# A change to a kernel

A Trainium2 kernel in Tile. Each change is traced through the code before it is run; then its result is given, and at the end why.

## The inputs

From the reference program:

~~~python
kernel_name = 'mk_conv_attn_hybrid_d2_conv_nhwc384_2615e8'
~~~

The reference program's inputs, by name, type and shape:

~~~text
x: float32 [4, 32, 32, 384]
L0_conv_w_q: float32 [384, 384]
L0_conv_b_q: float32 [384]
L0_conv_w_off0: float32 [3, 3, 64, 384]
L0_conv_b_off0: float32 [384]
L0_conv_ln_g: float32 [384]
L0_conv_ln_b: float32 [384]
L0_conv_w_offp: float32 [64, 2]
L0_conv_w_k: float32 [384, 384]
L0_conv_b_k: float32 [384]
L0_conv_w_v: float32 [384, 384]
L0_conv_b_v: float32 [384]
L0_conv_w_out: float32 [384, 384]
L0_conv_b_out: float32 [384]
L0_conv_rpe: float32 [63, 63, 6]
L1_attn_qkv_w: float32 [384, 1152]
L1_attn_qkv_b: float32 [1152]
L1_attn_proj_w: float32 [384, 384]
L1_attn_proj_b: float32 [384]
L1_attn_lambda_k1: float32 [12, 32]
L1_attn_lambda_v1: float32 [12, 32]
L1_attn_lambda_k2: float32 [12, 32]
L1_attn_lambda_v2: float32 [12, 32]
L1_ffn_gate_w: float32 [384, 4]
L1_ffn_gate_b: float32 [4]
L1_ffn_w1: float32 [4, 384, 1536]
L1_ffn_b1: float32 [4, 1536]
L1_ffn_w2: float32 [4, 1536, 384]
L1_ffn_b2: float32 [4, 384]
~~~

## The kernel

This version passes the check below. Parts that the changes do not touch are left out, as marked.

~~~python
import math
from contextlib import ExitStack
import numpy as np
import concourse.bass as bass
import concourse.tile as tile
from concourse import mybir
from concourse.masks import make_identity
from concourse._compat import with_exitstack
F32 = mybir.dt.float32
I32 = mybir.dt.int32
AF = mybir.ActivationFunctionType
ALU = mybir.AluOpType
AX = mybir.AxisListType
PSUM = bass.MemoryType.PSUM
DRAM = bass.MemoryType.DRAM
P = 128
B, HI, WI, NC = 4, 32, 32, 384
N = HI * WI
NB = N // P
CK = NC // P
G, GC = 6, 64
WP = WI + 2
NPIX = (HI + 1) * WP
R_IN = 25
U_LO = 46
U_N = 96
F_N = 64
WIN = 33
WROWS = 17
# ... lines 30 to 35 stand in the diff
    return bass.AP(ap.tensor, ap.offset, dims)
@with_exitstack
def body(
    ctx: ExitStack,
    tc: tile.TileContext,
    x, w_q, b_q, w_off0, b_off0, ln_g, ln_b, w_offp, w_k, b_k, w_v, b_v, w_out, b_out, rpe,
    qkv_w, qkv_b, proj_w, proj_b, lam_k1, lam_v1, lam_k2, lam_v2,
    gate_w, gate_b, w1, b1, w2, b2,
    c_ref, c_base, c_up, c_gauss,
    out,
):
    nc = tc.nc
    ctx.enter_context(nc.allow_non_contiguous_dma(reason="images and small vectors"))
    dram = ctx.enter_context(tc.tile_pool(name="dram", bufs=1, space=DRAM))
    const = ctx.enter_context(tc.tile_pool(name="const", bufs=1))
    xpool = ctx.enter_context(tc.tile_pool(name="x", bufs=1))
    xs_in = x.rearrange("b h w c -> b (h w) c")
    xb = []
    for b in range(B):
        t = xpool.tile([P, NB, NC], F32, tag=f"x{b}", name=f"x{b}")
        nc.sync.dma_start(t, xs_in[b].rearrange("(k p) c -> p k c", p=P))
        xb.append(t)
    ident = const.tile([P, P], F32, tag="ident", name="ident")
    make_identity(nc, ident)
    ones = const.tile([P, P], F32, tag="ones", name="ones")
    nc.vector.memset(ones, 1.0)
    BK, BO, BQ, B1 = CK, 2 * CK, 3 * CK, 4 * CK
    NROW = B1 + E_N * HC
    cols = const.tile([P, NROW], F32, tag="cols", name="cols")
    bw = [const.tile([P, NB, G, 4], F32, tag=f"bw{b}", name=f"bw{b}") for b in range(B)]
    widx = [const.tile([P, NB, G, 2], I32, tag=f"widx{b}", name=f"widx{b}") for b in range(B)]
    q_d = [dram.tile([CK, P, N], F32, tag=f"q_d{b}", name=f"q_d{b}") for b in range(B)]
    k_d = [dram.tile([CK, P, N], F32, tag=f"k_d{b}", name=f"k_d{b}") for b in range(B)]
# ... lines 69 to 74 stand in the diff
        a = pool.tile(shape, F32, tag="rs_a", name=f"{name}_a")
        nc.vector.tensor_scalar(a, var, eps, None, ALU.add)
        r = pool.tile(shape, F32, tag="rs_r", name=f"{name}_r")
        nc.scalar.activation(r, a, AF.Sqrt)
        nc.vector.reciprocal(r, r)
        t = pool.tile(shape, F32, tag="rs_t", name=f"{name}_t")
        nc.vector.tensor_tensor(t, r, r, ALU.mult)
        nc.vector.tensor_tensor(t, t, a, ALU.mult)
        nc.vector.tensor_scalar(t, t, -0.5, 1.5, ALU.mult, ALU.add)
        nc.vector.tensor_tensor(r, r, t, ALU.mult)
        return r
    with tc.tile_pool(name="a_w", bufs=1) as aw, tc.tile_pool(name="a_1", bufs=1) as a1, tc.tile_pool(
        name="a_2", bufs=2
    ) as a2, tc.tile_pool(name="a_s", bufs=2) as asm, tc.tile_pool(
        name="a_mm", bufs=3, space=PSUM
    ) as pmm, tc.tile_pool(name="a_tr", bufs=2, space=PSUM) as ptr, tc.tile_pool(
        name="a_st", bufs=2, space=PSUM
    ) as pst:
        rows = aw.tile([NROW, P], F32, tag="rows", name="rows")
        for at, src, n in (
            (0, b_q, CK),
            (BK, b_k, CK),
            (BO, b_off0, CK),
            (BQ, qkv_b[0:NC], CK),
        ):
            nc.scalar.dma_start(rows[at : at + n, :], src.rearrange("(a p) -> a p", p=P))
        nc.scalar.dma_start(rows[B1:NROW, :], b1.rearrange("e (a p) -> (e a) p", p=P))
# ... lines 102 to 107 stand in the diff
        nc.gpsimd.memset(wc, 0.0)
        w_taps = w_off0.rearrange("i j c d -> c (i j) d")
        for g in range(G):
            r0 = (g % 2) * GC
            nc.sync.dma_start(
                wc[r0 : r0 + GC, :, g // 2, r0 : r0 + GC], w_taps[:, :, g * GC : (g + 1) * GC]
# ... lines 114 to 119 left out
        row_bcast(lng, ln_g)
        lnb = aw.tile([P, NC], F32, tag="lnb", name="lnb")
        row_bcast(lnb, ln_b)
        bv = aw.tile([P, NC], F32, tag="bv", name="bv")
        row_bcast(bv, b_v)
        wp = aw.tile([P, GC, 2], F32, tag="wp", name="wp")
        row_bcast(wp.rearrange("p c t -> p (c t)"), w_offp.rearrange("c t -> (c t)"))
        ref = aw.tile([P, NB, 2], F32, tag="ref", name="ref")
        nc.scalar.dma_start(ref, c_ref)
        base = aw.tile([P, 2, G], F32, tag="base", name="base")
        nc.scalar.dma_start(base, c_base)
# ... lines 131 to 143 left out
        nc.vector.tensor_scalar(uh, u1, 0.5, None, ALU.mult)
# ... lines 145 to 150 left out
        nc.vector.tensor_tensor(
            uv[:, :, K0 + 1 :, 1], uh[:, :, 0 : R_IN - 1], uh[:, :, 1:R_IN], ALU.add
        )
        tv = table.rearrange("(h f u) j -> h u f j", h=G, f=F_N)
        for h in range(G):
            row = u2[:, h, :]
            nc.gpsimd.dma_start(
                tv[h], bass.AP(row.tensor, row.offset, [list(row.ap[0]), [1, F_N], [1, WIN]])
# ... lines 159 to 163 left out
        for b in range(B):
            iv = image(b)
            for e in range(2):
                edge = 0 if e == 0 else HI
                nc.gpsimd.dma_start(iv[:, edge, :, e, :], bc(zero[:, :], 1, WP))
                y0 = 1 - e
                for side in (0, WP - 1):
                    nc.gpsimd.dma_start(iv[:, y0 : y0 + HI, side, e, :], bc(zero[:, :], 1, HI))
        def transposed(dst, src, name):
            for c in range(CK):
                pt = ptr.tile([P, 512], F32, tag="tr", name=f"pt_{name}_{c}")
                for k in range(4):
                    nc.tensor.transpose(
                        pt[:, k * P : (k + 1) * P], src[:, k, c * P : (c + 1) * P], ident
                    )
                if c % 2:
                    nc.scalar.copy(dst[:, c, :], pt)
                else:
                    nc.vector.tensor_copy(dst[:, c, :], pt)
        def front(b):
            xt = xb[b]
            inv = 1.0 / (N * (NC // 32))
            def group_mean(src, name):
                ps = pst.tile([P, 512], F32, tag="st", name=f"ps_{name}")
                for k in range(NB):
                    nc.tensor.matmul(
                        ps[:, :NC], ones, src(k), start=(k == 0), stop=(k == NB - 1)
                    )
                m = asm.tile([P, 32], F32, tag="gm", name=name)
                nc.vector.tensor_reduce(
                    m, ps[:, :NC].rearrange("p (g c) -> p g c", c=12), AX.X, ALU.add
                )
                nc.vector.tensor_scalar(m, m, inv, None, ALU.mult)
# ... lines 197 to 199 left out
            def of_group(m):
                return bc(bc(m[:, :], 1, NB), 3, 12)
# ... lines 202 to 204 left out
            nc.vector.tensor_tensor(by_group(xn), by_group(xt), of_group(m), ALU.subtract)
            sq = []
            for f in range(2):
                t = a2.tile([P, NB // 2, NC], F32, tag="half", bufs=1, name=f"sq{b}_{f}")
                nc.scalar.activation(t, xn[:, 4 * f : 4 * f + 4, :], AF.Square)
                sq.append(t)
            yield
            va = group_mean(lambda k: sq[k // 4][:, k % 4, :], f"gvar{b}")
            r = rstd_of(asm, va, 1e-5, [P, 32], f"grstd{b}")
            nc.vector.tensor_tensor(by_group(xn), by_group(xn), of_group(r), ALU.mult)
            yield
            xnT = a1.tile([P, CK, N], F32, tag="T", name=f"xnT{b}")
# ... lines 217 to 221 left out
            for c in range(CK):
                for f in range(2):
# ... lines 224 to 232 left out
                    nc.scalar.activation(
# ... lines 234 to 236 left out
                        bias=cols[:, c : c + 1],
                    )
                    qt = a2.tile([P, 512], F32, tag="kt", name=f"qt{b}_{c}_{f}")
                    nc.vector.tensor_scalar(qt, ps, cols[:, c : c + 1], None, ALU.add)
# ... lines 241 to 251 left out
            oT = a1.tile([P, CK, N], F32, tag="T", name=f"oT{b}")
            for c in range(CK):
                for f in range(2):
                    ps = pmm.tile([P, 512], F32, tag="mm", name=f"pso{b}_{c}_{f}")
                    for t in range(9):
                        dy, dx = divmod(t, 3)
# ... lines 258 to 264 left out
                    nc.scalar.activation(
# ... lines 266 to 268 left out
                        bias=cols[:, BO + c : BO + c + 1],
# ... lines 270 to 272 left out
            mv = asm.tile([P, NB, 2], F32, tag="mv", name=f"omv{b}")
            for k in range(NB):
                pt = ptr.tile([P, 512], F32, tag="tr", name=f"pt_o{b}_{k}")
# ... lines 276 to 280 left out
                st = asm.tile([P, 6], F32, tag="bn", name=f"obn{b}_{k}")
# ... lines 282 to 284 left out
        def tail(b):
            o, mv = normed[b]
# ... lines 287 to 296 left out
            for t in range(2):
                for f in range(2):
                    blocks = slice(4 * f, 4 * f + 4)
# ... lines 300 to 312 left out
            nc.vector.tensor_scalar(pos, off, HI / 2.0, None, ALU.mult)
            nc.vector.tensor_tensor(pos, pos, bc(ref[:, :, :], 2, G), ALU.add)
            def floor(dst, src, name):
                i = asm.tile([P, NB, G, 2], I32, tag="fl_i", name=f"{name}_i")
                nc.vector.tensor_copy(i, src)
                nc.vector.tensor_copy(dst, i)
                gt = asm.tile([P, NB, G, 2], F32, tag="fl_g", name=f"{name}_g")
                nc.vector.tensor_tensor(gt, dst, src, ALU.is_gt)
                nc.vector.tensor_tensor(dst, dst, gt, ALU.subtract)
            w = asm.tile([P, NB, G, 2], F32, tag="w", name=f"w{b}")
            nc.vector.tensor_scalar(w, pos, 0.5, None, ALU.add)
            fl = asm.tile([P, NB, G, 2], F32, tag="fl", name=f"fl{b}")
            floor(fl, w, f"fl{b}")
            nc.vector.tensor_scalar(fl, fl, 0.0, float(WP - 2), ALU.max, ALU.min)
            nc.vector.tensor_tensor(w, w, fl, ALU.subtract)
            nc.vector.tensor_scalar(w, w, 0.0, 1.0, ALU.max, ALU.min)
            ad = asm.tile([P, NB, G], F32, tag="ad", name=f"ad{b}")
            nc.vector.scalar_tensor_tensor(
                ad, fl[:, :, :, 1], float(WP), fl[:, :, :, 0], ALU.mult, ALU.add
            )
            nc.vector.tensor_tensor(ad, ad, bc(base[:, 0, :], 1, NB), ALU.add)
            pidx = asm.tile([P, NB, G], I32, tag="pidx", name=f"pidx{b}")
            nc.vector.tensor_copy(pidx, ad)
            s = asm.tile([P, NB, G, 2], F32, tag="s", name=f"s{b}")
            nc.vector.tensor_scalar(s, pos, -1.0, 1.0, ALU.mult, ALU.add)
            nc.vector.tensor_scalar(s, s, float(-U_LO), float(F_N - 1 - U_LO), ALU.max, ALU.min)
            fs = asm.tile([P, NB, G, 2], F32, tag="fs", name=f"fs{b}")
            floor(fs, s, f"fs{b}")
            nc.vector.tensor_tensor(s, s, fs, ALU.subtract)
            for t, at in ((1, 0), (0, 2)):
                nc.vector.tensor_scalar(bw[b][:, :, :, at], s[:, :, :, t], -1.0, 1.0, ALU.mult, ALU.add)
                nc.vector.tensor_copy(bw[b][:, :, :, at + 1], s[:, :, :, t])
            nc.vector.scalar_tensor_tensor(
                ad, fs[:, :, :, 0], float(U_N), fs[:, :, :, 1], ALU.mult, ALU.add
            )
            nc.vector.tensor_tensor(ad, ad, bc(base[:, 1, :], 1, NB), ALU.add)
            nc.vector.tensor_copy(widx[b][:, :, :, 0], ad)
            nc.vector.tensor_scalar(widx[b][:, :, :, 1], ad, 16.0, None, ALU.add)
            img_b = img[b][:, :]
            for f in range(2):
                xs = a2.tile([P, NB // 2, NC], F32, tag="xs", name=f"xs{b}_{f}")
                for k4 in range(4):
                    k = 4 * f + k4
                    ga = a2.tile([P, G, 2, 2 * GC], F32, tag="ga", name=f"ga{b}_{k}")
                    for g in range(G):
                        nc.gpsimd.indirect_dma_start(
                            out=ga[:, g].rearrange("p s c -> p (s c)"),
                            out_offset=None,
                            in_=img_b,
                            in_offset=bass.IndirectOffsetOnAxis(ap=pidx[:, k, g : g + 1], axis=0),
                        )
                    d = a2.tile([P, G, 2 * GC], F32, tag="d", name=f"d{b}_{k}")
                    nc.vector.tensor_tensor(d, ga[:, :, 1, :], ga[:, :, 0, :], ALU.subtract)
                    nc.vector.tensor_tensor(d, d, bc(w[:, k, :, 0], 2, 2 * GC), ALU.mult)
                    nc.vector.tensor_tensor(d, d, ga[:, :, 0, :], ALU.add)
                    xk = xs[:, k4, :].rearrange("p (g c) -> p g c", c=GC)
                    nc.vector.tensor_tensor(xk, d[:, :, GC:], d[:, :, :GC], ALU.subtract)
                    nc.vector.tensor_tensor(xk, xk, bc(w[:, k, :, 1], 2, GC), ALU.mult)
                    nc.vector.tensor_tensor(xk, xk, d[:, :, :GC], ALU.add)
# ... lines 372 to 374 left out
                for c in range(CK):
# ... lines 376 to 385 left out
                    nc.vector.tensor_scalar(
                        kt, ps, cols[:, BK + c : BK + c + 1], GC**-0.5, ALU.add, ALU.mult
                    )
                    nc.sync.dma_start(k_d[b][c][:, f * 512 : (f + 1) * 512], kt)
                for k4 in range(4):
# ... lines 391 to 401 left out
                    nc.vector.tensor_tensor(vt, ps[:, :NC], bv, ALU.add)
# ... lines 403 to 405 left out
        for b in range(B + 1):
            ahead = front(b) if b < B else iter(())
            behind = tail(b - 1) if b > 0 else iter(())
            left = True
            while left:
                left = False
                for part in (ahead, ahead, behind):
                    left = next(part, part) is not part or left
    cw_ctx = ExitStack()
    cw = cw_ctx.enter_context(tc.tile_pool(name="c_w", bufs=1))
# ... lines 416 to 420 left out
    row_bcast(bkv, qkv_b[NC : 3 * NC])
    bproj = cw.tile([P, NC], F32, tag="bproj", name="bproj")
    row_bcast(bproj, proj_b)
    gm = cw.tile([P, CK, P], F32, tag="gm", name="gm")
    nc.scalar.dma_start(gm, bc(c_gauss, 1, CK))
    lam = []
    for n, (lk, lv) in enumerate(((lam_k1, lam_v1), (lam_k2, lam_v2))):
        lt = []
        for src in (lk, lv):
            t = cw.tile([P, CK, D1], F32, tag=f"lam{len(lt)}", name=f"lam{n}_{len(lt)}")
            for c in range(CK):
                nc.scalar.dma_start(t[:, c, :], bc(src[4 * c : 4 * c + 4, :], 1, D1))
            lt.append(t)
        nc.vector.tensor_tensor(lt[0], lt[0], lt[1], ALU.mult)
        s = cw.tile([P, CK], F32, tag=f"lams{n}", name=f"lams{n}")
        nc.vector.tensor_reduce(s, lt[0], AX.X, ALU.add)
        nc.scalar.activation(s, s, AF.Exp)
        lam.append(s)
    lf = cw.tile([P, CK], F32, tag="lf", name="lf")
    nc.vector.tensor_tensor(lf, lam[0], lam[1], ALU.subtract)
    lam_init = 0.8 - 0.6 * math.exp(-0.3 * (2 - 1))
    nc.vector.tensor_scalar(lf, lf, lam_init, None, ALU.add)
    nc.vector.tensor_scalar(lf, lf, -1.0, 1.0, ALU.mult, ALU.add)
    nc.vector.tensor_tensor(gm, gm, bc(lf[:, :], 2, P), ALU.mult)
    with tc.tile_pool(name="b_w", bufs=1) as bwp, tc.tile_pool(name="b_qkv", bufs=2) as bq, tc.tile_pool(
        name="b_win", bufs=6
    ) as bwin, tc.tile_pool(name="b_t", bufs=2) as bt, tc.tile_pool(
        name="b_bias", bufs=16
    ) as bbias, tc.tile_pool(name="b_e", bufs=2) as be, tc.tile_pool(
        name="b_at", bufs=1
    ) as bat, tc.tile_pool(name="b_s", bufs=3) as bs, tc.tile_pool(
        name="b_ps", bufs=2, space=PSUM
    ) as bps, tc.tile_pool(name="b_pt", bufs=2, space=PSUM) as bpt, tc.tile_pool(
        name="b_po", bufs=1, space=PSUM
    ) as bpo:
        wo = bwp.tile([P, CK, NC], F32, tag="wo", name="wo")
        nc.scalar.dma_start(wo, w_out.rearrange("(a p) d -> p a d", p=P))
# ... lines 458 to 463 stand in the diff
        ao = {}
        attn = {}
        def load(b, c):
            q = bq.tile([P, N], F32, tag="q", name=f"q{b}_{c}")
            nc.sync.dma_start(q, q_d[b][c])
            k = bq.tile([P, N], F32, tag="k", name=f"k{b}_{c}")
# ... lines 470 to 475 left out
        def bias(u, nb):
            b, h, f = u
            win = bwin.tile([P, WROWS * WIN], F32, tag="win", name=f"win{b}_{h}_{f}_{nb}")
            nc.gpsimd.indirect_dma_start(
                out=win,
                out_offset=None,
                in_=table_ap,
                in_offset=bass.IndirectOffsetOnAxis(ap=widx[b][:, nb, h, f : f + 1], axis=0),
# ... lines 484 to 488 left out
            nc.vector.scalar_tensor_tensor(tf, win[:, WIN:], wt[1], tf, ALU.mult, ALU.add)
            o = bbias.tile([P, 16, WI], F32, tag="bias", name=f"bias{b}_{h}_{f}_{nb}")
            nc.scalar.activation(o, t[:, :, 0:WI], AF.Copy, scale=wt[2])
            nc.vector.scalar_tensor_tensor(o, t[:, :, 1:WIN], wt[3], o, ALU.mult, ALU.add)
            biases[u, nb] = o.rearrange("p y x -> p (y x)")
        def scores(u, mb):
# ... lines 495 to 498 left out
            ps = bps.tile([P, N], F32, tag="s", name=f"s{b}_{h}_{f}_{mb}")
            for n in range(2):
# ... lines 501 to 507 left out
                for j in range(4):
                    nb = 4 * n + j
                    nc.tensor.matmul(
                        ps[:, nb * P : (nb + 1) * P],
                        biases[u, nb][:, mb * P : (mb + 1) * P],
                        ident,
# ... lines 514 to 517 left out
        def softmax(u, mb, ps):
            nm = bs.tile([P, 1], F32, tag="nm", name="nm")
            nc.vector.tensor_reduce(nm, ps, AX.X, ALU.max, negate=True)
            e = be.tile([P, N], F32, tag="e", name="e")
            sm = bs.tile([P, 1], F32, tag="sm", name="sm")
            nc.scalar.activation(e, ps, AF.Exp, bias=nm, accum_out=sm)
            ri = bs.tile([P, 1], F32, tag="ri", name="ri")
            nc.vector.reciprocal(ri, sm)
            dg = bs.tile([P, P], F32, tag="dg", name="dg")
            nc.vector.tensor_scalar(dg, ident, ri, None, ALU.mult)
            return e, dg
        def transposed_weights(u, mb, e, dg):
            if mb == 0:
                attn[u] = bat.tile([P, NB, 512], F32, tag="at", name="at{}_{}_{}".format(*u))
            for n in range(2):
                pt = bpt.tile([P, 4, P], F32, tag="pt", name="pt")
                for j in range(4):
                    nb = 4 * n + j
                    nc.tensor.matmul(
                        pt[:, j, :], e[:, nb * P : (nb + 1) * P], dg, start=True, stop=True
                    )
                dst = attn[u][:, 4 * n : 4 * n + 4, mb * P : (mb + 1) * P]
                if n:
                    nc.scalar.copy(dst, pt)
                else:
                    nc.vector.tensor_copy(dst, pt)
        def values(u):
# ... lines 545 to 547 left out
            if b not in ao:
                ao[b] = bat.tile([P, CK, N], F32, tag="ao", name=f"ao{b}")
# ... lines 550 to 561 left out
        def project(b):
            for k in range(NB):
# ... lines 564 to 573 left out
                nc.vector.tensor_tensor(y, po[:, :NC], bo, ALU.add)
                nc.vector.tensor_tensor(xb[b][:, k, :], xb[b][:, k, :], y, ALU.add)
        load(0, 0)
        for nb in range(NB):
            bias(units[0], nb)
# ... lines 579 to 581 left out
        done = None
        for i, (n, mb) in enumerate(steps):
            u = units[n]
            if n + 1 < len(units):
                b2_, h2_, _ = units[n + 1]
                if mb == 0 and (b2_, h2_ // 2) not in pairs:
# ... lines 588 to 593 stand in the diff
                ps = scores(units[n2], mb2)
            if done is not None:
                values(done)
                if done[1:] == (G - 1, 1):
                    project(done[0])
                done = None
            transposed_weights(u, mb, e, dg)
            if mb == 3:
                done = u
# ... lines 603 to 615 stand in the diff
            st = small.tile([P, 6], F32, tag="bn", name=f"{name}bn{b}_{k}")
            nc.vector.bn_stats(st, xb[b][:, k, :])
            nc.vector.bn_aggr(mv[:, k, :], st)
        r = rstd_of(small, mv[:, :, 1], 1e-5, [P, NB], f"{name}r{b}")
        for k in range(NB):
            t = pool.tile([P, NC], F32, tag="ln", name=f"{name}{b}_{k}")
            nc.vector.tensor_scalar(
                t, xb[b][:, k, :], mv[:, k, 0:1], r[:, k : k + 1], ALU.subtract, ALU.mult
            )
            yield k, t
    with tc.tile_pool(name="c_1", bufs=1) as c1, tc.tile_pool(name="c_2", bufs=2) as c2, tc.tile_pool(
# ... lines 627 to 633 stand in the diff
                pt = ctr.tile([P, CK, P], F32, tag="tr", name=f"c_tr{b}_{k}")
                for c in range(CK):
                    nc.tensor.transpose(pt[:, c, :], t[:, c * P : (c + 1) * P], ident)
                nc.scalar.copy(xT[:, :, k * P : (k + 1) * P], pt)
            fm = c1.tile([P, NB, 2 * NC], F32, tag="fm", name=f"fm{b}")
            for k in range(NB):
                kv = c2.tile([P, 2 * NC], F32, tag="kv", name=f"kv{b}_{k}")
                for n in range(2):
                    ps = cmm.tile([P, 512], F32, tag="mm", name=f"c_kv{b}_{k}_{n}")
                    for cc in range(CK):
                        nc.tensor.matmul(
                            ps[:, :NC],
                            xT[:, cc, k * P : (k + 1) * P],
# ... lines 647 to 650 left out
                    nc.vector.tensor_tensor(
                        kv[:, n * NC : (n + 1) * NC], ps[:, :NC], bkv[:, n * NC : (n + 1) * NC], ALU.add
                    )
                ex = c2.tile([P, 2 * NC], F32, tag="ex", name=f"ex{b}_{k}")
                nc.vector.tensor_scalar(ex, kv, 0.0, None, ALU.min)
                nc.scalar.activation(ex, ex, AF.Exp)
                nc.vector.scalar_tensor_tensor(fm[:, k, :], kv, 0.0, ex, ALU.max, ALU.add)
            qT = c1.tile([P, CK, N], F32, tag="qT", name=f"c_qT{b}")
            for c in range(CK):
                for f in range(2):
                    ps = cmm.tile([P, 512], F32, tag="mm", name=f"c_q{b}_{c}_{f}")
                    for cc in range(CK):
                        nc.tensor.matmul(
                            ps,
                            qkvw[:, cc, c * P : (c + 1) * P],
                            xT[:, cc, f * 512 : (f + 1) * 512],
# ... lines 667 to 669 left out
                    nc.vector.tensor_scalar(
                        qT[:, c, f * 512 : (f + 1) * 512],
                        ps,
                        cols[:, BQ + c : BQ + c + 1],
                        D1**-0.5,
                        ALU.add,
                        ALU.mult,
                    )
            pa = ca.tile([P, CK, P], F32, tag="a", name=f"pa{b}")
            for c in range(CK):
                for k in range(NB):
                    nc.tensor.matmul(
                        pa[:, c, :],
                        fm[:, k, c * P : (c + 1) * P],
                        fm[:, k, NC + c * P : NC + (c + 1) * P],
                        start=(k == 0),
                        stop=(k == NB - 1),
# ... lines 687 to 693 stand in the diff
                    nc.tensor.matmul(
                        ps, am[:, c, :], qT[:, c, f * 512 : (f + 1) * 512], start=True, stop=True
                    )
                    nc.scalar.copy(oT[:, c, f * 512 : (f + 1) * 512], ps)
            for k in range(NB):
                ps = cmm.tile([P, 512], F32, tag="mm", name=f"c_y{b}_{k}")
                for c in range(CK):
                    nc.tensor.matmul(
                        ps[:, :NC],
                        oT[:, c, k * P : (k + 1) * P],
                        projw[:, c, :],
                        start=(c == 0),
                        stop=(c == CK - 1),
                    )
# ... lines 708 to 840 stand in the diff
    "L0_conv_b_out", "L0_conv_rpe", "L1_attn_qkv_w", "L1_attn_qkv_b", "L1_attn_proj_w", "L1_attn_proj_b",
    "L1_attn_lambda_k1", "L1_attn_lambda_v1", "L1_attn_lambda_k2", "L1_attn_lambda_v2", "L1_ffn_gate_w",
    "L1_ffn_gate_b", "L1_ffn_w1", "L1_ffn_b1", "L1_ffn_w2", "L1_ffn_b2",
]
def _constants():
    tok = np.arange(N).reshape(NB, P).T
    c_ref = np.stack([tok % WI, tok // WI], -1).astype(np.float32)
    g = np.arange(G)
    base = np.stack([g * NPIX, (g * F_N + U_LO) * U_N + U_LO])
    c_base = np.broadcast_to(base, (P, 2, G)).astype(np.float32)
    c_up = np.zeros((R_IN, U_N), np.float32)
    for u in range(U_N):
        k, odd = divmod(u - U_LO, 2)
        for row, weight in ((k, 0.5 if odd else 1.0), (k + 1, 0.5 if odd else 0.0)):
            if 1 <= row <= R_IN:
                c_up[row - 1, u] += weight
# ... lines 857 to 862 left out
def kernel(**inputs):
# ... lines 864 to 868 left out
    for name, value in given.items():
        a = np.ascontiguousarray(value)
        arrays[f"in_{name}"] = a
        args.append(
            nc.dram_tensor(f"in_{name}", a.shape, mybir.dt.from_np(a.dtype), kind="ExternalInput").ap()
        )
    args.append(nc.dram_tensor("out_0", (B, HI, WI, NC), F32, kind="ExternalOutput").ap())
# ... lines 876 to 879 left out
~~~

## The check

Each version is built for the chip and then run in the instruction-level simulator with its race detector on. The run must end, and the outputs must be finite and agree with the reference within bounds. A version can fail by a data race, a semaphore race, a deadlock, NaN or inf, wrong values, a read of memory that it has not written, or a refusal by the build. The simulator fills memory that was never written with NaN and refuses most reads of bytes that still belong to an earlier tile. Tile gives a tile its slot at its first write; tiles of one tag take their slots in the order in which the code first writes them, while other ready work may be reordered; a deadlock over slots is found when the kernel is built.

## Change 1, to the kernel above

~~~diff
--- before.py
+++ after.py
@@ -30,6 +30,10 @@
 H1, D1 = 12, 32
 E_N, HID = 4, 1536
 HC = HID // P
+CAP = N * B + 512
+ROWS = E_N * CAP + 2048
+PHASES = [(0, 512, 1), (1, 512, 4), (2, 512, 4), (3, 512, 4), (3, 256, 9)]
+N_BLK = sum(p[2] for p in PHASES)
 def bc(ap, axis, n):
     dims = [list(d) for d in ap.ap]
     dims.insert(axis, [0, n])
@@ -69,6 +73,8 @@
     v_d = [dram.tile([N, NC], F32, tag=f"v_d{b}", name=f"v_d{b}") for b in range(B)]
     img = [dram.tile([G * NPIX, 2 * GC], F32, tag=f"img{b}", name=f"img{b}") for b in range(B)]
     table = dram.tile([G * F_N * U_N, WIN], F32, tag="table", name="table")
+    xl_d = dram.tile([ROWS, NC], F32, tag="xl_d", name="xl_d")
+    b1_d = dram.tile([E_N, P, HC], F32, tag="b1_d", name="b1_d")
     def row_bcast(dst, src):
         nc.scalar.dma_start(dst, bc(src, 0, P))
     def rstd_of(pool, var, eps, shape, name):
@@ -102,6 +108,9 @@
         pt = ptr.tile([P, 512], F32, tag="tr", name="pt_rows")
         nc.tensor.transpose(pt[:, :NROW], rows, ident[:NROW, :NROW])
         nc.vector.tensor_copy(cols, pt[:, :NROW])
+        nc.sync.dma_start(
+            b1_d.rearrange("e p a -> p e a"), cols[:, B1:NROW].rearrange("p (e a) -> p e a", e=E_N)
+        )
         wq = aw.tile([P, CK, NC], F32, tag="wq", name="wq")
         nc.sync.dma_start(wq, w_q.rearrange("(a p) d -> p a d", p=P))
         wc = aw.tile([P, 9, CK, P], F32, tag="wc", name="wc")
@@ -458,6 +467,12 @@
         bo = bwp.tile([P, NC], F32, tag="bo", name="bo")
         row_bcast(bo, b_out)
         table_ap = table[:, :]
+        blank = bwp.tile([P, NC], F32, tag="blank", name="blank")
+        nc.gpsimd.memset(blank, 0.0)
+        def clear(j):
+            nc.sync.dma_start(
+                xl_d[512 * j : 512 * (j + 1), :].rearrange("(k p) c -> p k c", p=P), bc(blank[:, :], 1, 4)
+            )
         units = [(b, h, f) for b in range(B) for h in range(G) for f in range(2)]
         pairs = {}
         biases = {}
@@ -588,6 +603,8 @@
                     load(b2_, h2_ // 2)
                 for nb in share[mb]:
                     bias(units[n + 1], nb)
+            if i % 4 == 2 and i // 4 < ROWS // 512:
+                clear(i // 4)
             e, dg = softmax(u, mb, ps)
             if i + 1 < len(steps):
                 n2, mb2 = steps[i + 1]
@@ -603,13 +620,27 @@
         values(done)
         project(done[0])
     dw0 = ctx.enter_context(tc.tile_pool(name="d_w0", bufs=1, side="right"))
-    def expert(pool, e):
-        t1 = pool.tile([P, CK, HID], F32, tag="w1", name=f"w1_{e}")
-        nc.sync.dma_start(t1, w1[e].rearrange("(a p) d -> p a d", p=P))
-        t2 = pool.tile([P, HC, NC], F32, tag="w2", name=f"w2_{e}")
-        nc.sync.dma_start(t2, w2[e].rearrange("(a p) d -> p a d", p=P))
-        return t1, t2
-    experts = {0: expert(dw0, 0)}
+    rt = ctx.enter_context(tc.tile_pool(name="rt", bufs=1, side="right"))
+    tri = rt.tile([P, P], F32, tag="tri", name="tri")
+    nc.gpsimd.affine_select(
+        tri, ones, pattern=[[1, P]], compare_op=ALU.is_gt, fill=0.0, base=0, channel_multiplier=-1
+    )
+    gw = rt.tile([P, CK, E_N], F32, tag="gw", name="gw")
+    nc.scalar.dma_start(gw, gate_w.rearrange("(a p) e -> p a e", p=P))
+    gb = rt.tile([P, E_N], F32, tag="gb", name="gb")
+    row_bcast(gb, gate_b)
+    slots = [rt.tile([P, NB, 2], I32, tag=f"slots{b}", name=f"slots{b}") for b in range(B)]
+    swt = [rt.tile([P, NB, 2], F32, tag=f"swt{b}", name=f"swt{b}") for b in range(B)]
+    run = rt.tile([P, E_N], F32, tag="run", name="run")
+    at = rt.tile([P, E_N], F32, tag="at", name="at")
+    for e in range(E_N):
+        nc.gpsimd.memset(run[:, e : e + 1], float(e * CAP))
+        nc.gpsimd.memset(at[:, e : e + 1], float(e * CAP))
+    num = rt.tile([1, 16], F32, tag="num", name="num")
+    num_i = rt.tile([1, 16], I32, tag="num_i", name="num_i")
+    nc.gpsimd.iota(num_i, pattern=[[1, 16]], base=0, channel_multiplier=0)
+    nc.vector.tensor_copy(num, num_i)
+    btab = rt.tile([1, N_BLK, 2], I32, tag="btab", name="btab")
     def layer_norm(pool, small, b, name):
         mv = small.tile([P, NB, 2], F32, tag="mv", name=f"{name}mv{b}")
         for k in range(NB):
@@ -627,7 +658,145 @@
         name="c_s", bufs=2
     ) as cs, tc.tile_pool(name="c_mm", bufs=4, space=PSUM) as cmm, tc.tile_pool(
         name="c_tr", bufs=2, space=PSUM
-    ) as ctr, tc.tile_pool(name="c_a", bufs=1, space=PSUM) as ca:
+    ) as ctr, tc.tile_pool(name="c_a", bufs=1, space=PSUM) as ca, tc.tile_pool(
+        name="c_g", bufs=1, space=PSUM
+    ) as cg:
+        def gate(b):
+            tn = c1.tile([P, NB, NC], F32, tag="tn", name=f"tn{b}")
+            pg = cg.tile([P, 3, NB, E_N], F32, tag="g", name=f"pg{b}")
+            mv = cs.tile([P, NB, 2], F32, tag="mv", name=f"d_lnmv{b}")
+            for k in range(NB):
+                st = cs.tile([P, 6], F32, tag="bn", name=f"d_lnbn{b}_{k}")
+                nc.vector.bn_stats(st, xb[b][:, k, :])
+                nc.vector.bn_aggr(mv[:, k, :], st)
+            r = rstd_of(cs, mv[:, :, 1], 1e-5, [P, NB], f"d_lnr{b}")
+            for k in range(NB):
+                nc.vector.tensor_scalar(
+                    tn[:, k, :], xb[b][:, k, :], mv[:, k, 0:1], r[:, k : k + 1], ALU.subtract, ALU.mult
+                )
+                pt = ctr.tile([P, CK, P], F32, tag="tr", name=f"d_tr{b}_{k}")
+                for c in range(CK):
+                    nc.tensor.transpose(pt[:, c, :], tn[:, k, c * P : (c + 1) * P], ident)
+                tT = c2.tile([P, CK, P], F32, tag="tT", name=f"d_tT{b}_{k}")
+                nc.scalar.copy(tT, pt)
+                for c in range(CK):
+                    nc.tensor.matmul(
+                        pg[:, 0, k, :], tT[:, c, :], gw[:, c, :], start=(c == 0), stop=(c == CK - 1)
+                    )
+            sc = cs.tile([P, NB, E_N], F32, tag="sc", name=f"sc{b}")
+            nc.vector.tensor_tensor(sc, pg[:, 0], bc(gb[:, :], 1, NB), ALU.add)
+            mx = cs.tile([P, NB], F32, tag="mx", name=f"mx{b}")
+            nc.vector.tensor_reduce(mx, sc, AX.X, ALU.max)
+            nc.vector.tensor_tensor(sc, sc, bc(mx[:, :], 2, E_N), ALU.subtract)
+            nc.scalar.activation(sc, sc, AF.Exp)
+            nc.vector.tensor_reduce(mx, sc, AX.X, ALU.add)
+            nc.vector.reciprocal(mx, mx)
+            nc.vector.tensor_tensor(sc, sc, bc(mx[:, :], 2, E_N), ALU.mult)
+            cnt = cs.tile([P, NB, E_N], F32, tag="cnt", name=f"cnt{b}")
+            gt = cs.tile([P, NB], F32, tag="gt", name=f"gt{b}")
+            for e in range(E_N):
+                first = True
+                for j in range(E_N):
+                    if j == e:
+                        continue
+                    dst = cnt[:, :, e] if first else gt
+                    nc.vector.tensor_tensor(
+                        dst, sc[:, :, j], sc[:, :, e], ALU.is_ge if j < e else ALU.is_gt
+                    )
+                    if not first:
+                        nc.vector.tensor_tensor(cnt[:, :, e], cnt[:, :, e], gt, ALU.add)
+                    first = False
+            nc.vector.tensor_scalar(cnt, cnt, 1.5, None, ALU.is_lt)
+            nc.vector.tensor_tensor(sc, sc, cnt, ALU.mult)
+            nc.vector.tensor_reduce(mx, sc, AX.X, ALU.add)
+            nc.vector.tensor_scalar(mx, mx, 1e-9, None, ALU.add)
+            nc.vector.reciprocal(mx, mx)
+            nc.vector.tensor_tensor(sc, sc, bc(mx[:, :], 2, E_N), ALU.mult)
+            nc.tensor.matmul(pg[:, 1], tri, cnt, start=True, stop=True)
+            nc.tensor.matmul(pg[:, 2], ones, cnt, start=True, stop=True)
+            pre = cs.tile([P, NB, E_N], F32, tag="pre", name=f"pre{b}")
+            nc.vector.tensor_copy(pre[:, 0, :], run)
+            for k in range(1, NB):
+                nc.vector.tensor_tensor(pre[:, k, :], pre[:, k - 1, :], pg[:, 2, k - 1, :], ALU.add)
+            nc.vector.tensor_tensor(run, pre[:, NB - 1, :], pg[:, 2, NB - 1, :], ALU.add)
+            nc.vector.tensor_tensor(pre, pre, pg[:, 1], ALU.add)
+            sel = cs.tile([P, 2, NB, E_N], F32, tag="sel", name=f"sel{b}")
+            nc.vector.memset(sel[:, 1, :, 0], 0.0)
+            nc.vector.tensor_copy(sel[:, 1, :, 1], cnt[:, :, 0])
+            for e in range(2, E_N):
+                nc.vector.tensor_tensor(sel[:, 1, :, e], sel[:, 1, :, e - 1], cnt[:, :, e - 1], ALU.add)
+            nc.vector.tensor_tensor(sel[:, 1], sel[:, 1], cnt, ALU.mult)
+            nc.vector.tensor_tensor(sel[:, 0], cnt, sel[:, 1], ALU.subtract)
+            for s_ in range(2):
+                t = cs.tile([P, NB, E_N], F32, tag="selt", name=f"selt{b}_{s_}")
+                nc.vector.tensor_tensor(t, sel[:, s_], pre, ALU.mult)
+                sl = cs.tile([P, NB], F32, tag="sl", name=f"sl{b}_{s_}")
+                nc.vector.tensor_reduce(sl, t, AX.X, ALU.add)
+                nc.vector.tensor_copy(slots[b][:, :, s_], sl)
+                t = cs.tile([P, NB, E_N], F32, tag="selt", name=f"selw{b}_{s_}")
+                nc.vector.tensor_tensor(t, sel[:, s_], sc, ALU.mult)
+                nc.vector.tensor_reduce(swt[b][:, :, s_], t, AX.X, ALU.add)
+            for k in range(NB):
+                for s_ in range(2):
+                    i = nc.gpsimd.indirect_dma_start(
+                        out=xl_d[:, :],
+                        out_offset=bass.IndirectOffsetOnAxis(ap=slots[b][:, k, s_ : s_ + 1], axis=0),
+                        in_=tn[:, k, :],
+                        in_offset=None,
+                    )
+                    scatters.append(i)
+            i0 = 0
+            for ph, size, n in PHASES:
+                if ph == b:
+                    last = i0 + n == N_BLK
+                    s1 = lambda w, nm: cs.tile([1, w], F32, tag=f"r_{nm}", name=f"r_{nm}{i0}")
+                    a = s1(E_N, "a")
+                    nc.vector.tensor_tensor(a, run[0:1, :], at[0:1, :], ALU.subtract)
+                    nc.vector.tensor_scalar(
+                        a, a, float(size - 1 if last else 0), 1.0 / size, ALU.add, ALU.mult
+                    )
+                    ai = cs.tile([1, E_N], I32, tag="r_ai", name=f"r_ai{i0}")
+                    nc.vector.tensor_copy(ai, a)
+                    fl = s1(E_N, "fl")
+                    nc.vector.tensor_copy(fl, ai)
+                    g_ = s1(E_N, "g")
+                    nc.vector.tensor_tensor(g_, fl, a, ALU.is_gt)
+                    nc.vector.tensor_tensor(fl, fl, g_, ALU.subtract)
+                    pa = s1(E_N, "pa")
+                    nc.vector.memset(pa[:, 0:1], 0.0)
+                    for e in range(1, E_N):
+                        nc.vector.tensor_tensor(
+                            pa[:, e : e + 1], pa[:, e - 1 : e], fl[:, e - 1 : e], ALU.add
+                        )
+                    v = s1(E_N, "v")
+                    nc.vector.scalar_tensor_tensor(
+                        v, pa, float(-size), at[0:1, :], ALU.mult, ALU.add
+                    )
+                    row = s1(16, "row")
+                    nc.vector.tensor_scalar(row, num, float(size), v[:, 0:1], ALU.mult, ALU.add)
+                    ex = s1(16, "ex")
+                    nc.vector.memset(ex, 0.0)
+                    dv = s1(E_N, "dv")
+                    nc.vector.tensor_tensor(dv[:, 1:], v[:, 1:], v[:, : E_N - 1], ALU.subtract)
+                    for e in range(1, E_N):
+                        ind = s1(16, "ind")
+                        nc.vector.tensor_scalar(ind, num, pa[:, e : e + 1], None, ALU.is_ge)
+                        nc.vector.tensor_tensor(ex, ex, ind, ALU.add)
+                        nc.vector.scalar_tensor_tensor(
+                            row, ind, dv[:, e : e + 1], row, ALU.mult, ALU.add
+                        )
+                    nc.vector.tensor_copy(btab[:, i0 : i0 + n, 0], ex[:, :n])
+                    nc.vector.tensor_copy(btab[:, i0 : i0 + n, 1], row[:, :n])
+                    if not last:
+                        nc.vector.tensor_scalar(pa, pa, -1.0, float(n), ALU.mult, ALU.add)
+                        nc.vector.tensor_scalar(pa, pa, 0.0, None, ALU.max)
+                        nc.vector.tensor_tensor(pa, pa, fl, ALU.min)
+                        nc.vector.scalar_tensor_tensor(
+                            at[0:1, :], pa, float(size), at[0:1, :], ALU.mult, ALU.add
+                        )
+                i0 += n
+        scatters = []
+        scattered = []
         for b in range(B):
             xT = c1.tile([P, CK, N], F32, tag="xT", name=f"c_xT{b}")
             for k, t in layer_norm(c2, cs, b, "c_ln"):
@@ -687,7 +856,7 @@
                     )
             am = c2.tile([P, CK, P], F32, tag="am", name=f"am{b}")
             nc.vector.tensor_tensor(am, pa, gm, ALU.mult)
-            oT = c1.tile([P, CK, N], F32, tag="oT", name=f"c_oT{b}")
+            oT = c1.tile([P, CK, N], F32, tag="xT", name=f"c_oT{b}")
             for c in range(CK):
                 for f in range(2):
                     ps = cmm.tile([P, 512], F32, tag="mm", name=f"c_o{b}_{c}_{f}")
@@ -708,133 +877,124 @@
                 y = c2.tile([P, NC], F32, tag="y", name=f"c_ysb{b}_{k}")
                 nc.vector.tensor_tensor(y, ps[:, :NC], bproj, ALU.add)
                 nc.vector.tensor_tensor(xb[b][:, k, :], xb[b][:, k, :], y, ALU.add)
+            gate(b)
+            scattered.append(len(scatters))
     cw_ctx.close()
-    NBT = B * NB
-    with tc.tile_pool(name="d_x", bufs=1) as dx, tc.tile_pool(name="d_w1", bufs=1) as dw1, tc.tile_pool(
-        name="d_2", bufs=2
-    ) as d2p, tc.tile_pool(name="d_s", bufs=2) as ds_:
-        gw = dx.tile([P, CK, E_N], F32, tag="gw", name="gw")
-        nc.scalar.dma_start(gw, gate_w.rearrange("(a p) e -> p a e", p=P))
-        gb = dx.tile([P, E_N], F32, tag="gb", name="gb")
-        row_bcast(gb, gate_b)
-        b2t = dx.tile([P, E_N, NC], F32, tag="b2t", name="b2t")
-        row_bcast(b2t.rearrange("p e c -> p (e c)"), b2.rearrange("e c -> (e c)"))
-        experts[1] = expert(dw1, 1)
-        xT = [dx.tile([P, CK, N], F32, tag=f"xT{b}", name=f"d_xT{b}") for b in range(B)]
-        sc = dx.tile([P, NBT, E_N], F32, tag="sc", name="sc")
-        with tc.tile_pool(name="d_tr", bufs=3, space=PSUM) as dtr, tc.tile_pool(
-            name="d_g", bufs=2, space=PSUM
-        ) as dg_:
-            for b in range(B):
-                pg = dg_.tile([P, NB, E_N], F32, tag="g", name=f"pg{b}")
-                for k, t in layer_norm(d2p, ds_, b, "d_ln"):
-                    pt = dtr.tile([P, CK, P], F32, tag="tr", name=f"d_tr{b}_{k}")
-                    for c in range(CK):
-                        nc.tensor.transpose(pt[:, c, :], t[:, c * P : (c + 1) * P], ident)
-                    nc.scalar.copy(xT[b][:, :, k * P : (k + 1) * P], pt)
-                    for c in range(CK):
-                        nc.tensor.matmul(
-                            pg[:, k, :],
-                            xT[b][:, c, k * P : (k + 1) * P],
-                            gw[:, c, :],
-                            start=(c == 0),
-                            stop=(c == CK - 1),
-                        )
-                nc.vector.tensor_tensor(
-                    sc[:, b * NB : (b + 1) * NB, :], pg, bc(gb[:, :], 1, NB), ALU.add
+    out_t = out.rearrange("b h w c -> b (h w) c")
+    with tc.tile_pool(name="d_w1", bufs=1) as dw1, tc.tile_pool(name="d_2", bufs=2) as d2p, tc.tile_pool(
+        name="d_h", bufs=3
+    ) as dh, tc.tile_pool(name="d_g", bufs=4) as dgp, tc.tile_pool(
+        name="d_ph", bufs=2, space=PSUM
+    ) as dph, tc.tile_pool(name="d_tr", bufs=2, space=PSUM) as dtr, tc.tile_pool(
+        name="d_acc", bufs=1, space=PSUM
+    ) as dacc:
+        blocks = [(b, size) for b, size, n in PHASES for _ in range(n)]
+        SP = [mybir.EngineType.SP]
+        stores = []
+        def fetch(i):
+            b, size = blocks[i]
+            why = "the table is made of clipped counts"
+            e = nc.values_load(
+                btab[0:1, i, 0:1], engines=SP, min_val=0, max_val=E_N - 1,
+                skip_runtime_bounds_check_because=why,
+            )
+            r = nc.values_load(
+                btab[0:1, i, 1:2], engines=SP, min_val=0, max_val=ROWS - size,
+                skip_runtime_bounds_check_because=why,
+            )
+            pool = dw1 if i % 2 else dw0
+            xr = d2p.tile([P, 4, NC], F32, tag="xr", name=f"xr{i}")
+            nc.sync.dma_start(
+                xr[:, : size // P, :],
+                xl_d[bass.DynSlice(r, size), :].rearrange("(k p) c -> p k c", p=P),
+            )
+            t1 = pool.tile([P, CK, HID], F32, tag="w1", name=f"w1_{i}")
+            nc.sync.dma_start(
+                t1, w1[bass.DynSlice(e, 1)].rearrange("o (a p) d -> p (o a) d", p=P)
+            )
+            t2 = pool.tile([P, HC, NC], F32, tag="w2", name=f"w2_{i}")
+            nc.sync.dma_start(
+                t2, w2[bass.DynSlice(e, 1)].rearrange("o (a p) d -> p (o a) d", p=P)
+            )
+            c1_ = d2p.tile([P, HC], F32, tag="b1c", name=f"b1c{i}")
+            nc.sync.dma_start(c1_, b1_d[bass.DynSlice(e, 1)].rearrange("o p a -> (o p) a"))
+            r2 = d2p.tile([P, NC], F32, tag="b2r", name=f"b2r{i}")
+            nc.sync.dma_start(r2, bc(b2[bass.DynSlice(e, 1)].rearrange("o c -> (o c)"), 0, P))
+            return dict(size=size, r=r, xr=xr, w1=t1, w2=t2, b1=c1_, b2=r2)
+        def turn(d, i):
+            d["xT"] = xT = d2p.tile([P, CK, 512], F32, tag="dxT", name=f"d_xT{i}")
+            for c in range(CK):
+                pt = dtr.tile([P, 512], F32, tag="tr", name=f"e_tr{i}_{c}")
+                for k in range(d["size"] // P):
+                    nc.tensor.transpose(
+                        pt[:, k * P : (k + 1) * P], d["xr"][:, k, c * P : (c + 1) * P], ident
+                    )
+                nc.vector.tensor_copy(xT[:, c, : d["size"]], pt[:, : d["size"]])
+        def hidden(d, hc):
+            n = d["size"]
+            ph = dph.tile([P, 512], F32, tag="ph", name="ph")
+            for c in range(CK):
+                nc.tensor.matmul(
+                    ph[:, :n],
+                    d["w1"][:, c, hc * P : (hc + 1) * P],
+                    d["xT"][:, c, :n],
+                    start=(c == 0),
+                    stop=(c == CK - 1),
                 )
-            mx = dx.tile([P, NBT], F32, tag="mx", name="mx")
-            nc.vector.tensor_reduce(mx, sc, AX.X, ALU.max)
-            nc.vector.tensor_tensor(sc, sc, bc(mx[:, :], 2, E_N), ALU.subtract)
-            nc.scalar.activation(sc, sc, AF.Exp)
-            nc.vector.tensor_reduce(mx, sc, AX.X, ALU.add)
-            nc.vector.reciprocal(mx, mx)
-            nc.vector.tensor_tensor(sc, sc, bc(mx[:, :], 2, E_N), ALU.mult)
-            cnt = dx.tile([P, NBT, E_N], F32, tag="cnt", name="cnt")
-            gt = dx.tile([P, NBT], F32, tag="gt", name="gt")
-            for e in range(E_N):
-                first = True
-                for j in range(E_N):
-                    if j == e:
-                        continue
-                    dst = cnt[:, :, e] if first else gt
-                    nc.vector.tensor_tensor(
-                        dst, sc[:, :, j], sc[:, :, e], ALU.is_ge if j < e else ALU.is_gt
-                    )
-                    if not first:
-                        nc.vector.tensor_tensor(cnt[:, :, e], cnt[:, :, e], gt, ALU.add)
-                    first = False
-            nc.vector.tensor_scalar(cnt, cnt, 1.5, None, ALU.is_lt)
-            nc.vector.tensor_tensor(sc, sc, cnt, ALU.mult)
-            nc.vector.tensor_reduce(mx, sc, AX.X, ALU.add)
-            nc.vector.tensor_scalar(mx, mx, 1e-9, None, ALU.add)
-            nc.vector.reciprocal(mx, mx)
-            nc.vector.tensor_tensor(sc, sc, bc(mx[:, :], 2, E_N), ALU.mult)
-            for b in range(B):
-                for k in range(NB):
-                    for e in range(E_N):
-                        nc.vector.scalar_tensor_tensor(
-                            xb[b][:, k, :],
-                            b2t[:, e, :],
-                            sc[:, b * NB + k, e : e + 1],
-                            xb[b][:, k, :],
-                            ALU.mult,
-                            ALU.add,
-                        )
-        out_t = out.rearrange("b h w c -> b (h w) c")
-        with tc.tile_pool(name="d_h", bufs=3) as dh, tc.tile_pool(
-            name="d_ph", bufs=4, space=PSUM
-        ) as dph, tc.tile_pool(name="d_acc", bufs=1, space=PSUM) as dacc:
-            work = [(e, tb, hc) for e in range(E_N) for tb in range(2 * B) for hc in range(HC)]
-            def hidden(e, tb, hc):
-                t1, _ = experts[e]
-                b, f = divmod(tb, 2)
-                ph = dph.tile([P, 512], F32, tag="ph", name="ph")
-                for c in range(CK):
-                    nc.tensor.matmul(
-                        ph,
-                        t1[:, c, hc * P : (hc + 1) * P],
-                        xT[b][:, c, f * 512 : (f + 1) * 512],
-                        start=(c == 0),
-                        stop=(c == CK - 1),
-                    )
-                h = dh.tile([P, 512], F32, tag="h", name="h")
-                at = B1 + e * HC + hc
-                nc.scalar.activation(h, ph, AF.Gelu, bias=cols[:, at : at + 1])
-                return h
-            h = hidden(*work[0])
-            acc = None
-            for i, (e, tb, hc) in enumerate(work):
-                if tb == 0 and hc == 0 and 1 <= e < E_N - 1:
-                    experts[e + 1] = expert(dw0 if (e + 1) % 2 == 0 else dw1, e + 1)
-                nxt = hidden(*work[i + 1]) if i + 1 < len(work) else None
+            h = dh.tile([P, 512], F32, tag="h", name="h")
+            nc.scalar.activation(h[:, :n], ph[:, :n], AF.Gelu, bias=d["b1"][:, hc : hc + 1])
+            return h
+        cur = fetch(0)
+        turn(cur, 0)
+        h = hidden(cur, 0)
+        for i in range(N_BLK):
+            nxt = None
+            for hc in range(HC):
+                if hc == 1 and i + 1 < N_BLK:
+                    nxt = fetch(i + 1)
+                if hc == HC - 3 and nxt:
+                    turn(nxt, i + 1)
+                if hc + 1 < HC:
+                    h2 = hidden(cur, hc + 1)
+                else:
+                    h2 = hidden(nxt, 0) if nxt else None
+                nk = cur["size"] // P
                 if hc == 0:
                     acc = [
-                        dacc.tile([P, 512], F32, tag=f"acc{s}", name=f"acc{s}_{e}_{tb}") for s in range(4)
+                        dacc.tile([P, 512], F32, tag=f"acc{s}", name=f"acc{s}_{i}") for s in range(nk)
                     ]
-                for s in range(4):
+                for s in range(nk):
                     nc.tensor.matmul(
                         acc[s][:, :NC],
                         h[:, s * P : (s + 1) * P],
-                        experts[e][1][:, hc, :],
+                        cur["w2"][:, hc, :],
                         start=(hc == 0),
                         stop=(hc == HC - 1),
                     )
-                if hc == HC - 1:
-                    b, f = divmod(tb, 2)
-                    for s in range(4):
-                        k = 4 * f + s
-                        nc.vector.scalar_tensor_tensor(
-                            xb[b][:, k, :],
-                            acc[s][:, :NC],
-                            sc[:, b * NB + k, e : e + 1],
-                            xb[b][:, k, :],
-                            ALU.mult,
-                            ALU.add,
-                        )
-                        if e == E_N - 1:
-                            nc.sync.dma_start(out_t[b, k * P : (k + 1) * P, :], xb[b][:, k, :])
-                h = nxt
+                h = h2
+            y = d2p.tile([P, 4, NC], F32, tag="y", name=f"y{i}")
+            for s in range(nk):
+                nc.vector.tensor_tensor(y[:, s, :], acc[s][:, :NC], cur["b2"], ALU.add)
+            st = nc.sync.dma_start(
+                xl_d[bass.DynSlice(cur["r"], cur["size"]), :].rearrange("(k p) c -> p k c", p=P),
+                y[:, :nk, :],
+            )
+            stores.append(st)
+            cur = nxt
+        for b in range(B):
+            for k in range(NB):
+                for s_ in range(2):
+                    ga = dgp.tile([P, NC], F32, tag="yg", name=f"yg{b}_{k}_{s_}")
+                    nc.gpsimd.indirect_dma_start(
+                        out=ga,
+                        out_offset=None,
+                        in_=xl_d[:, :],
+                        in_offset=bass.IndirectOffsetOnAxis(ap=slots[b][:, k, s_ : s_ + 1], axis=0),
+                    )
+                    nc.vector.scalar_tensor_tensor(
+                        xb[b][:, k, :], ga, swt[b][:, k, s_ : s_ + 1], xb[b][:, k, :], ALU.mult, ALU.add
+                    )
+                nc.sync.dma_start(out_t[b, k * P : (k + 1) * P, :], xb[b][:, k, :])
 _INS = [
     "x", "L0_conv_w_q", "L0_conv_b_q", "L0_conv_w_off0", "L0_conv_b_off0", "L0_conv_ln_g", "L0_conv_ln_b",
     "L0_conv_w_offp", "L0_conv_w_k", "L0_conv_b_k", "L0_conv_w_v", "L0_conv_b_v", "L0_conv_w_out",
~~~

### Trace

**1. Hunks.**
- Constants: CAP = 4608, ROWS = 20480, and PHASES giving N_BLK = 1+4+4+4+9 = 22.
- DRAM tiles `xl_d` [20480, 384] and `b1_d` [4, 128, 12]. `b1_d` is filled from `cols`.
- Attention stage: tile `blank`, and `clear(j)` of 512 rows on the sync queue.
- After attention: `dw0` starts empty. A right-side pool `rt` holds `tri`, gate weights, `slots`, `swt`, `run`, `at`, `num`, `btab`.
- C stage: PSUM pool `c_g`, and `gate(b)` (norm, gate, top-2, ranks, scatter, block table). `oT` takes tag `xT`.
- D stage: per-block dynamic fetch, two matmuls, store in place, then a gather weighted by `swt`.

**2. Is all of `xl_d` written before a block read?** `clear` runs at i = 2, 6, ..., 158 for j = 0..39, because `i // 4 < ROWS // 512` = 40. There are 48 units × 4 = 192 steps, so j = 39 is reached. 40 × 512 = 20480 rows, all of them. `blank` is memset before, and its source view [P, 4 (step 0), 384] matches the destination p, k, c. Unscattered rows read as zero, not NaN.

**3. `b1_d`.** `cols[:, B1:NROW]` is 48 columns in order e·12+a. It is split as p, e, a and written to `b1_d` seen as p, e, a. The DMA follows `tensor_copy(cols, ...)`. The old bias column was B1 + e·HC + hc, so the values are identical.

**4. Is the rank right?** `tri` keeps 1 where j − p > 0. A matmul gives lhsT.T @ rhs, so `pg[:, 1]` at m counts the selected p < m, an exclusive prefix. `pg[:, 2]` is the total per block k on every partition. `pre[0] = run`, `pre[k] = pre[k-1] + total[k-1]`, and `run` takes `pre[7] + total[7]`. `run` starts at e·4608, so slots are unique integers, exact in fp32. One expert takes at most 4096 rows, below 4608.

**5. Top-2.** Ties use `is_ge` for j < e and `is_gt` otherwise, a strict order, so exactly two experts have cnt < 1.5. `sel[:, 1, :, e]` is the count of earlier selected experts times cnt, hence 0 or 1. `sel[:, 0]` is the remainder. Each reduction picks one slot and one weight. Element 0 of `sel[:, 1]` is memset.

**6. PSUM for `pg`.** 3×8×4 fp32 is 384 bytes, one bank. Does a `start` damage other groups? Per the Trainium skill's PSUM page, `first_mm` clears the bits of the whole bank but not the data. Each group k finishes all three c before k+1 starts, and the rank matmuls are single. No open group is cut, and finished data stays. C stage banks: 4 + 2 + 1 + 1 = 8. D stage: 2 + 2 + 4 = 8. Each VectorE instruction takes at most one PSUM input (`pre` with `pg`, `gb` with `pg`).

**7. Are the block counts sufficient?** Phase 0: 2048 rows in four experts; the floors of 512 sum to at least (2048−2044)/512 > 0, so at least 1. Phases 1, 2 and 3: pending 3584 each time, (3584−2044)/512 = 3.01, so at least 4. Afterwards 1536 remain; ceilings of 256 sum to at most (1536+1020)/256 = 9.98, so at most 9. Every row is covered.

**8. Table arithmetic.** `pa` is the prefix of `fl`. `v = at − size·pa`, `row = size·j + v[e]` through `dv`, and `ex` counts pa[e] ≤ j for e = 1..3. `dv[:, 0]` is never written, but only `dv[:, e]` with e ≥ 1 is read. `at` advances by min(fl, max(n − pa, 0)) blocks. The conversion to int is corrected by `g_`, whatever its rounding. In the final phase at least six 256-row ceilings are real, so at most three spare blocks run past expert 3's rows: below 13824 + 4096 + 256 + 768 = 18944, inside 20480 and on cleared rows. A partial block of expert e ends below the next CAP boundary. All blocks are disjoint.

**9. `oT` on tag `xT`, bufs=1.** `oT` is first written after the kv and q matmuls that last read `xT`. The next `xT` is written after the projection reads `oT`. The order is acyclic. `tn` likewise waits for its 16 scatters, which depend on nothing later.

**10. C stage space, bytes per partition.** x 49152; const 512+512+256+3072+1536 = 5888; `c_w` about 25440, with `qkvw` and `projw` taken from their use since their lines are left out; `dw0` 36864; `rt` 1504; `c_1` 12288+24576+12288+12288 = 61440; `c_2` 2×12288 = 24576; `c_s` 2×1472 = 2944. Total 207808, against about 208 KiB, so it fits by about 5,000. The D stage is near 182000. The attention stage gains 1536 for `blank`; its total cannot be formed, as lines are left out.

**11. D slots.** `fetch(i+1)` at hc = 1 writes the other weight pool, whose readers (block i−1) are earlier in the code. `turn(nxt)` comes at hc = 9 and `hidden(nxt, 0)` at hc = 11. At hc = 0 of i+1 the `acc` tags wait for the `y` adds of i, which precede. With size 256, nk = 2: only `acc0` and `acc1`, only `xT[:, c, :256]`, only `y[:, :2]`. Each matches what was written. Last trip i = 21: `nxt` is None and h2 is None. No slot cycle.

**12. DRAM ordering.** Scatters name `xl_d[:, :]`, so they meet the clears, each other and every fetch; Tile records the dependencies. Block stores and fetches go through DynSlice. The last gathers name the whole tile, after all stores. Could a store of i and fetch i+1 race? The true rows are disjoint by step 8, so even an untracked pair would not touch the same bytes. The unused lists `scatters`, `scattered` and `stores` remove no dependency.

**13. Dynamic operands.** `values_load` yields e in 0..3 and r ≤ ROWS − size. The merges "(o a)", "(o p)" and "(o c)" involve size-1 o. `bc(b2[...])` rebuilds the view with `ap.offset`. If that offset did not carry the register, all blocks would use row 0 of b2. The printed lines show the offset being passed on and nothing that drops it. Register r of block i stays live past fetch i+1, two blocks' worth.

**14. Result.** The old sum Σ sc·(acc + b2) equals `ga · swt` over the two slots, added into `xb[b]`, which is stored afterwards. The norm reads `xb[b]` after its residual add, as before.

**15. Weighing.** No fault was found. The riskiest new access is the dynamic fetch of `xl_d`, closed by the whole-tile scatter writes and the disjoint rows of the table. The remaining doubt is the builder's handling of the dynamic views and the unprinted attention-stage space. The forecast is that the version passes.

Verdict before the run: it passes the check (chance of passing: 76 in 100).

### Result

The version passed the check.

## Why change 1 passed

A near version produced NaN or inf:

~~~text
NonfiniteError: xl_d_104 has 95616 nan elements, 97.265625%
~~~

From that version to this one:

~~~diff
--- before.py
+++ after.py
@@ -75,5 +75,4 @@
     table = dram.tile([G * F_N * U_N, WIN], F32, tag="table", name="table")
     xl_d = dram.tile([ROWS, NC], F32, tag="xl_d", name="xl_d")
-    yl_d = dram.tile([ROWS, NC], F32, tag="yl_d", name="yl_d")
     b1_d = dram.tile([E_N, P, HC], F32, tag="b1_d", name="b1_d")
     def row_bcast(dst, src):
@@ -469,4 +468,10 @@
         row_bcast(bo, b_out)
         table_ap = table[:, :]
+        blank = bwp.tile([P, NC], F32, tag="blank", name="blank")
+        nc.gpsimd.memset(blank, 0.0)
+        def clear(j):
+            nc.sync.dma_start(
+                xl_d[512 * j : 512 * (j + 1), :].rearrange("(k p) c -> p k c", p=P), bc(blank[:, :], 1, 4)
+            )
         units = [(b, h, f) for b in range(B) for h in range(G) for f in range(2)]
         pairs = {}
@@ -599,4 +604,6 @@
                 for nb in share[mb]:
                     bias(units[n + 1], nb)
+            if i % 4 == 2 and i // 4 < ROWS // 512:
+                clear(i // 4)
             e, dg = softmax(u, mb, ps)
             if i + 1 < len(steps):
@@ -970,5 +977,5 @@
                 nc.vector.tensor_tensor(y[:, s, :], acc[s][:, :NC], cur["b2"], ALU.add)
             st = nc.sync.dma_start(
-                yl_d[bass.DynSlice(cur["r"], cur["size"]), :].rearrange("(k p) c -> p k c", p=P),
+                xl_d[bass.DynSlice(cur["r"], cur["size"]), :].rearrange("(k p) c -> p k c", p=P),
                 y[:, :nk, :],
             )
@@ -982,5 +989,5 @@
                         out=ga,
                         out_offset=None,
-                        in_=yl_d[:, :],
+                        in_=xl_d[:, :],
                         in_offset=bass.IndirectOffsetOnAxis(ap=slots[b][:, k, s_ : s_ + 1], axis=0),
                     )
~~~

The weak place is the padding of a 256-row block. The last phase, `(3, 256, 9)`, rounds each expert's remaining rows up (`size - 1 if last else 0`), so `fetch` reads rows of `xl_d` that no scatter filled.

Here `clear(j)` writes all of them first. With four steps a unit, 48 units give 192 steps; i = 2 to 158 gives j = 0 to 39, and 40 × 512 = 20480 = ROWS. The scatters in `gate` come later and replace only the real rows.

The near version lacks `blank`, `clear` and the call. Its message fits: 95616 / 0.97265625 = 98304 = 256 × 384, one block of the last phase. The NaN part is 95616 / 384 = 249 rows, so 7 rows held data. Which expert's tail, or whether another block's end, is not named.

The rule comes from the checker: DRAM never written is NaN, and reading it fails the run, although those rows are never gathered by `slots`. The message names only `xl_d`; whether a separate `yl_d` would fail by itself was not run. Harm on a chip from stale padding was not run either.

The trace in hindsight. The forecast was right. Step 2 decided it: it counted 40 clears over 20480 rows and noted that unscattered rows read as zero. Step 7 supplied the rounding that makes partial blocks, and step 8 kept spare blocks on cleared rows. Step 2's four steps per unit rests partly on the left-out definition of `steps`. Step 10 inferred `qkvw` and `projw` from their uses and left the attention total open; step 13 left open whether `bc` keeps the dynamic offset of b2. The pass settles the space for the builder and simulator, not for a chip; it leaves the offset of b2 open.

To carry over. When rows are scattered into a buffer and then read back in fixed-size blocks, count the rows that rounding up reads beyond those written, and find the write that fills every one of them before the first block read.
